# A change to a kernel

A Trainium2 kernel in raw Bass. Each change is traced through the code before it is run; then its result is given, and at the end why.

## The inputs

From the reference program:

~~~python
kernel_name = 'mk_vit_tower_d1_tok_img256_r4_06f017'
~~~

The reference program's inputs, by name, type and shape:

~~~text
x: float32 [32, 3, 64, 64]
L0_tok_W: float32 [64, 768]
L0_tok_b: float32 [64]
L0_attn_ln_g: float32 [64]
L0_attn_ln_b: float32 [64]
L0_attn_w_qkv: float32 [64, 768]
L0_attn_w_out: float32 [256, 64]
L0_attn_b_out: float32 [64]
L0_attn_res_kernel: float32 [8, 1, 33, 1]
L0_ffn_Wg: float32 [64, 8]
L0_ffn_bg: float32 [8]
L0_ffn_W1: float32 [8, 64, 128]
L0_ffn_b1: float32 [8, 128]
L0_ffn_W2: float32 [8, 128, 64]
L0_ffn_b2: float32 [8, 64]
~~~

## The kernel

This version passes the check below. Parts that the changes do not touch are left out, as marked.

~~~python
from contextlib import ExitStack
import numpy as np
import concourse.bass as bass
from concourse import mybir
F32 = mybir.dt.float32
BF16 = mybir.dt.bfloat16
F16 = mybir.dt.float16
ALU = mybir.AluOpType
ACT = mybir.ActivationFunctionType
AX = mybir.AxisListType.X
IMAGES = 32
TOKENS = 16
PADS = 112
ROWS = TOKENS + 1
PER_TILE = 7
TILES = -(-IMAGES // PER_TILE)
D = 64
HEADS = 8
DH = 32
CHUNKS = 6
EXPERTS = 8
HIDDEN = 128
ITERS = 6
EPS = 1e-5
BLOCKS = [min(PER_TILE, IMAGES - PER_TILE * t) for t in range(TILES)]
R = [ROWS * n for n in BLOCKS]
OFF = [ROWS * PER_TILE * t for t in range(TILES)]
RMAX = R[0]
ALL_ROWS = ROWS * IMAGES
C = HEADS * ROWS
WIDE = 128
ALPHA = 3.5
FAR = float(2.0 ** 100)
# ... lines 34 to 36 left out
CST = dict(ident=128, blocks=RMAX, wcol=ROWS, wsym=ROWS, eye=ROWS, selw=PER_TILE, winv=ROWS,
           before=EXPERTS * EXPERTS, farl=RMAX, farr=RMAX)
def starts(widths):
    out, at = {}, 0
    for name, w in widths.items():
        out[name] = (at, at + w)
        at += w
    return out, at
def vit_layer(nc, x_in, p128_in, p65_in, p119_in, b2_in, cst_in, out):
    with ExitStack() as ctx:
        def sb(name, shape, dt=F32):
            return ctx.enter_context(nc.sbuf_tensor(name, shape, dt))
        def sem(name):
            return ctx.enter_context(nc.semaphore(name))
# ... lines 51 to 60 left out
        def v128(name):
            return p128[:, col128[name][0]:col128[name][1]]
        def v65(name, rows=D):
            return p65[0:rows, col65[name][0]:col65[name][1]]
        def v119(name):
            return p119[:, col119[name][0]:col119[name][1]]
        def const(name, rows=128):
            return cst[0:rows, colc[name][0]:colc[name][1]]
        tokw = v128("tokw").rearrange("p (c e) -> p c e", c=CHUNKS)
# ... lines 70 to 88 left out
        zero = sb("zero", [RMAX, HEADS])
# ... lines 90 to 106 left out
        peakd = sb("peakd", [2, 2])
        scale = sb("scale", [RMAX, 1])
        rscale = sb("rscale", [RMAX, 1])
        ones2 = sb("ones2", [2, RMAX])
        bd = sb("bd", [RMAX, TILES, 2, HEADS, WIDE], F16)
        bd2 = sb("bd2", [RMAX, TILES, 2, HEADS, WIDE], F16)
        aT = sb("aT", [RMAX, TILES, 2, HEADS, WIDE], F16)
        a16 = sb("a16", [RMAX, TILES, 2, HEADS, ROWS], F16)
        x16 = sb("x16", [RMAX, TILES, 2, HEADS, ROWS], F16)
        x2_16 = sb("x2_16", [RMAX, TILES, 2, HEADS, ROWS], F16)
        w16 = sb("w16", [RMAX, TILES, 2, HEADS, ROWS], F16)
        blocks16 = sb("blocks16", [RMAX, RMAX], F16)
        ident16 = sb("ident16", [128, 128], F16)
        v3 = sb("v3", [RMAX, TILES, 3, HEADS * D], BF16)
        vrest = sb("vrest", [RMAX, 2, HEADS * D])
        toepbd = sb("toepbd", [RMAX, HEADS, RMAX])
        xm = sb("xm", [RMAX, TILES, HEADS, ROWS])
# ... lines 124 to 140 left out
        ps = ctx.enter_context(nc.psum_tensor("ps", [128, 8, 512], F32))
        def bank(b, rows, cols):
            return ps[0:rows, b, 0:cols]
        B_EMB, B_QK, B_V = 0, 1, 2
        B_COLS, AT_COLS = 0, D
        B_SCORE = 3
        B_XT, B_GRAM = 5, 5
        B_AT = 6
        B_WVO, B_PEAK, B_TOEP = 3, 0, 1
        def B_ITER(t): return 2 + t
        def B_YV(t): return t % 2
        B_ATT, B_FFN, B_MISC, B_UP, B_PICK = 2, 2, 3, 4, 6
        AT_FFN = 3 * D
        x_in_sem = [sem(f"x_loaded{t}") for t in range(TILES)]
        tokw_loaded, wv_loaded, p65_loaded = sem("tokw_loaded"), sem("wv_loaded"), sem("p65_loaded")
        p119_loaded, cst_loaded, ffn_loaded = sem("p119_loaded"), sem("cst_loaded"), sem("ffn_loaded")
        bias_loaded, tokb_loaded = sem("bias_loaded"), sem("tokb_loaded")
        stored = sem("stored")
        wvo_done, emb_done, xt_done, qk_done, v_done = (sem(n) for n in (
            "wvo_done", "emb_done", "xt_done", "qk_done", "v_done"))
        score_done, cols_done, gram_done, at_done = (sem(n) for n in (
            "score_done", "cols_done", "gram_done", "at_done"))
        toep_done, peakT_done, peakb_done = sem("toep_done"), sem("peakT_done"), sem("peakb_done")
        x2_done, prod_done = sem("x2_done"), sem("prod_done")
        yv_done, att_done, zt_done, gate_done = (sem(n) for n in ("yv_done", "att_done", "zt_done", "gate_done"))
        up_done, pickT_done, pickb_done, ffn_done = (sem(n) for n in (
            "up_done", "pickT_done", "pickb_done", "ffn_done"))
        dve_step = sem("dve_step")
        conv_read, base_complete = sem("conv_read"), sem("base_complete")
        setup_done, choose_step = sem("setup_done"), sem("choose_step")
        emb_read, arg_ready, xc_ready = sem("emb_read"), sem("arg_ready"), sem("xc_ready")
        k_ready, score_ready, score_read = sem("k_ready"), sem("score_ready"), sem("score_read")
        a_ready, abd_ready = sem("a_ready"), sem("abd_ready")
        peak_ready, peakd_ready = sem("peak_ready"), sem("peakd_ready")
        ah_ready = sem("ah_ready")
        al_ready = sem("al_ready")
        x_ready, xbd_ready, w_ready, x2l_ready, x2bd_ready = (sem(n) for n in (
            "x_ready", "xbd_ready", "w_ready", "x2l_ready", "x2bd_ready"))
        xh_ready, x2h_ready = sem("xh_ready"), sem("x2h_ready")
        xe_ready, wh_ready = sem("xe_ready"), sem("wh_ready")
        xl_ready, wl_ready = sem("xl_ready"), sem("wl_ready")
        x2bd_act_ready = sem("x2bd_act_ready")
        v_cut, v_cut_step = sem("v_cut"), sem("v_cut_step")
        yv1_ready, yvrest_ready, yv2_ready, yv3_ready = (sem(n) for n in (
            "yv1_ready", "yvrest_ready", "yv2_ready", "yv3_ready"))
        h2_read, arg2_ready, zn_ready = sem("h2_read"), sem("arg2_ready"), sem("zn_ready")
        gate_read, pick_ready, pickT_ready, hidm_ready, res_ready = (sem(n) for n in (
            "gate_read", "pick_ready", "pickT_ready", "hidm_ready", "res_ready"))
        wvo_ready, xnT_ready, qk_ready, v_ready, e_ready = (sem(n) for n in (
            "wvo_ready", "xnT_ready", "qk_ready", "v_ready", "e_ready"))
        cols_ready, gram_read, at_ready = sem("cols_ready"), sem("gram_read"), sem("at_ready")
        zT_ready, hid_ready = sem("zT_ready"), sem("hid_ready")
        xbd_act_ready = sem("xbd_act_ready")
        pool_setup, rstd_ready, rstd2_ready, base_ready, base_step = (sem(n) for n in (
            "pool_setup", "rstd_ready", "rstd2_ready", "base_ready", "base_step"))
        def x_tile(t, c):
            at = CHUNKS * OFF[t] + c * R[t]
            return x_sb[:, at:at + R[t]]
        def blocks(t, ap):
            return ap[:, :, None, :].broadcast_to([R[t], ap.shape[1], BLOCKS[t], ROWS])
        def mask(t, heads=HEADS):
            m = const("blocks", R[t])[:, 0:R[t]].rearrange("p (g c) -> p g c", c=ROWS)
            return m[:, None, :, :].broadcast_to([R[t], heads, BLOCKS[t], ROWS])
        def spread(engine_tt, dst, src, t, n):
            r = slice(0, R[t])
            shape = [R[t], 2 * HEADS, n, ROWS]
            m = blocks16[r, 0:n * ROWS].rearrange("p (g c) -> p g c", c=ROWS)
            return engine_tt(
                dst[r, t, :, :, 0:n * ROWS].rearrange("p s h (g c) -> p (s h) g c", c=ROWS),
                src[r, t].rearrange("p s h c -> p (s h) c")[:, :, None, :].broadcast_to(shape),
                m[:, None, :, :].broadcast_to(shape), ALU.mult)
        def by_image(ap):
            return ap.rearrange("p h (g c) -> p h g c", c=ROWS)
        ACT_BLOCKS = [2] * (TILES - 1) + [1]
        block = ctx.enter_context(nc.Block())
        fills = [("exponent", exponent[:], -0.5), ("xnT", xnT[:], 0.0), ("p65", p65[D:, :], 0.0),
                 ("wvo", wvo[D:, :], 0.0), ("kT", kT[:], 0.0),
                 ("peaks", peaks[:], 0.0), ("ones2", ones2[:], 1.0), ("zero", zero[:], 0.0),
                 ("b2", b2[:], 0.0), ("pickT", pickT[:], 0.0),
                 ("pickTb", pickTb[:], 0.0),
                 ("bd", bd[:, 0:TILES - 1, :, :, RMAX:], 0.0), ("bd", bd[:, TILES - 1, :, :, R[-1]:], 0.0),
                 ("aT", aT[:, 0:TILES - 1, :, :, RMAX:], 0.0), ("aT", aT[:, TILES - 1, :, :, R[-1]:], 0.0),
                 ("v", v[64:RMAX, TILES - 1, :], 0.0), ("base", base[64:RMAX, TILES - 1, :], 0.0),
                 ("bd2", bd2[:, 0:TILES - 1, :, :, RMAX:], 0.0), ("bd2", bd2[:, TILES - 1, :, :, R[-1]:], 0.0),
                 ("zT", zT[D:, :, :], 0.0), ("zT", zT[D:D + 1, :, :], 1.0)]
        def filled(name):
            return max(n + 1 for n, fill in enumerate(fills) if fill[0] == name)
        @block.sync
        def _(sp):
# ... lines 230 to 242 left out
            sp.wait_ge(stored, 16 * TILES)
        @block.gpsimd
        def _(pool):
            def fill(n):
                if n:
                    pool.wait_ge(pool_setup, n)
                nc.gpsimd.memset(fills[n][1], fills[n][2]).then_inc(pool_setup, 1)
            def rstd_of(t):
                r = slice(0, R[t])
                pool.wait_ge(arg_ready, 2 * (t + 1))
                nc.gpsimd.tensor_tensor(rstd[r, t, :], powarg[r, t, :], exponent[r, :],
                                        ALU.pow).then_inc(rstd_ready, 1)
            first = filled("kT")
            for n in range(first):
                fill(n)
            def base_of(t):
                r = slice(0, R[t])
                if t == 0:
                    pool.wait_ge(p119_loaded, 16)
                pool.wait_ge(xc_ready, 2 * (t + 1))
                nc.gpsimd.tensor_tensor(base[r, t, :], h[r, t, :], v119("bout")[r, :],
                                        ALU.add).then_inc(base_step, 1)
                pool.wait_ge(base_step, t + 1)
                nc.gpsimd.tensor_tensor(base[r, t, :], base[r, t, :], h2[r, t, :],
                                        ALU.add).then_inc(base_ready, 1)
            def cut_v(t):
                r = slice(0, R[t])
                pool.wait_ge(v_ready, t + 1)
                nc.gpsimd.tensor_copy(v3[r, t, 0], v[r, t]).then_inc(v_cut_step, 1)
                pool.wait_ge(v_cut_step, 3 * t + 1)
                nc.gpsimd.tensor_tensor(vrest[r, t % 2], v[r, t], v3[r, t, 0], ALU.subtract).then_inc(v_cut_step, 1)
                pool.wait_ge(v_cut_step, 3 * t + 2)
                nc.gpsimd.tensor_copy(v3[r, t, 1], vrest[r, t % 2]).then_inc(v_cut_step, 1)
                pool.wait_ge(v_cut_step, 3 * t + 3)
                nc.gpsimd.tensor_tensor(v3[r, t, 2], vrest[r, t % 2], v3[r, t, 1], ALU.subtract).then_inc(v_cut, 1)
            pool.wait_ge(pool_setup, first)
            rstd_of(0)
            for s in range(TILES + 1):
                if s + 1 < TILES:
                    rstd_of(s + 1)
                if s == 0:
                    for n in range(first, len(fills)):
                        fill(n)
                    pool.wait_ge(pool_setup, len(fills))
                if s >= 1:
                    cut_v(s - 1)
            for t in range(TILES):
                base_of(t)
            def second_x(t, count):
                pool.wait_ge(xh_ready, count)
                nc.gpsimd.tensor_tensor(x16[0:R[t], t, 1], xm[0:R[t], t], x16[0:R[t], t, 0], ALU.subtract
                                        ).then_inc(xl_ready, 1)
            def less_eye(t):
                eye = const("eye", R[t])[:, None, :].broadcast_to([R[t], HEADS, ROWS])
                nc.gpsimd.tensor_tensor(xe[0:R[t], t], xm[0:R[t], t], eye, ALU.subtract).then_inc(xe_ready, 1)
            for t in range(TILES):
                second_x(t, t + 1)
                less_eye(t)
            with pool.Fori(0, ITERS) as it:
                for t in range(TILES):
                    pool.wait_ge(w_ready, it * TILES + (t + 1))
                    nc.gpsimd.tensor_tensor(w16[0:R[t], t, 0], xw[0:R[t], t],
                                            zero[0:R[t], :, None].broadcast_to([R[t], HEADS, ROWS]), ALU.add
                                            ).then_inc(wh_ready, 1)
                    pool.wait_ge(wh_ready, it * TILES + (t + 1))
                    nc.gpsimd.tensor_tensor(w16[0:R[t], t, 1], xw[0:R[t], t], w16[0:R[t], t, 0], ALU.subtract
                                            ).then_inc(wl_ready, 1)
                for t in range(TILES):
# ... lines 311 to 313 left out
            pool.wait_ge(base_ready, TILES)
            nc.gpsimd.tensor_tensor(base[:, :, :], base[:, :, :], conv[:, :, :], ALU.add).then_inc(base_complete, 1)
            def third_yv(t):
                r, p = slice(0, R[t]), t % 2
                pool.wait_ge(yv2_ready, t + 1)
                nc.gpsimd.tensor_tensor(yv3[r, p, 2], yvrest[r, p], yv3[r, p, 1], ALU.subtract
                                        ).then_inc(yv3_ready, 1)
            third_yv(0)
            third_yv(1)
            for t in range(TILES):
                r = slice(0, R[t])
                pool.wait_ge(arg2_ready, t + 1)
                nc.gpsimd.tensor_tensor(rstd[r, t, 0:1], powarg[r, t, 0:1], exponent[r, 0:1],
                                        ALU.pow).then_inc(rstd2_ready, 1)
                if t + 2 < TILES:
                    third_yv(t + 2)
        @block.scalar
        def _(act):
            act.dma_start(p119[:, 0:D], p119_in[:, 0:D]).then_inc(tokb_loaded, 16)
            act.dma_start(cst[:, :], cst_in).then_inc(cst_loaded, 16)
            early, late = slice(0, col65["w1"][0]), slice(col65["w1"][0], n65)
            act.dma_start(p65[0:D, early], p65_in[0:D, early]).then_inc(p65_loaded, 16)
# ... lines 336 to 343 left out
            def turned(t):
                if t == 0:
                    act.wait_ge(p65_loaded, 16)
                    act.wait_ge(pool_setup, filled("xnT"))
                act.wait_ge(xt_done, t + 1)
                cols = slice(OFF[t], OFF[t] + R[t])
                nc.scalar.activation(
                    xnT[0:D, cols].rearrange("p (n s) -> p n s", s=ROWS)[:, :, 1:ROWS],
                    bank(B_XT, D, R[t]).rearrange("p (n s) -> p n s", s=ROWS)[:, :, 1:ROWS],
                    ACT.Identity, bias=ln[:, 1:2], scale=ln[:, 0:1]).then_inc(xnT_ready, 1)
            def q_k_out(t):
                p = t % 2
                if t == 0:
                    act.wait_ge(pool_setup, filled("kT"))
                    act.wait_ge(wvo_done, 1)
                    nc.scalar.copy(wvo[0:D, :], bank(B_WVO, D, HEADS * D)).then_inc(wvo_ready, 1)
                act.wait_ge(qk_done, t + 1)
                if t >= 2:
                    act.wait_ge(score_done, 2 * (t - 1))
                nc.scalar.activation(qT[:, p, :, 0:R[t]],
                                     bank(B_QK, 128, 2 * R[t]).rearrange("p (c n) -> p c n", c=2),
                                     ACT.Copy, scale=DH ** -0.5).then_inc(qk_ready, 1)
                for j in range(4):
                    rows = slice(DH * j, DH * j + DH)
                    nc.scalar.copy(kT[rows, p, :, j, 0:R[t]],
                                   ps[rows, B_QK, 2 * R[t]:4 * R[t]].rearrange("p (c n) -> p c n", c=2)
                                   ).then_inc(qk_ready, 1)
            def v_out(t):
                r = slice(0, R[t])
                act.wait_ge(v_done, t + 1)
                nc.scalar.copy(v[r, t, :], bank(B_V, R[t], HEADS * D)).then_inc(v_ready, 1)
            def softmax_exp(t):
                act.wait_ge(score_ready, t + 1)
                nc.scalar.activation(e[0:R[t], t % 2], score[0:R[t], t % 2], ACT.Exp).then_inc(e_ready, 1)
            def first_a(t):
                act.wait_ge(a_ready, 2 * t + 1)
                nc.scalar.copy(a16[0:R[t], t, 0], a[0:R[t], t]).then_inc(ah_ready, 1)
            def columns_out(t):
                act.wait_ge(cols_done, t + 1)
                nc.scalar.copy(colw[0:BLOCKS[t], t], ps[0:BLOCKS[t], B_COLS, AT_COLS:AT_COLS + C].rearrange(
                    "p (h c) -> p h c", c=ROWS)).then_inc(cols_ready, 1)
            def gram_out(t):
                act.wait_ge(gram_done, t + 1)
                nc.scalar.copy(xm[0:R[t], t], bank(B_GRAM, R[t], C).rearrange(
                    "p (h c) -> p h c", c=ROWS)).then_inc(gram_read, 1)
            def turned_a(t, part):
                if t == 0 and part == 0:
                    act.wait_ge(pool_setup, filled("aT"))
                act.wait_ge(at_done, 2 * t + part + 1)
                nc.scalar.copy(aT[0:R[t], t, part, :, 0:R[t]],
                               ps[0:R[t], B_AT + part, :].bitcast(F16).rearrange("p (h n) -> p h n", h=HEADS)[:, :, 0:R[t]]
                               ).then_inc(at_ready, 1)
            for s in range(TILES + 2):
                if s < TILES:
                    turned(s)
                if s >= 2:
                    columns_out(s - 2)
                    gram_out(s - 2)
                if 1 <= s <= TILES:
                    softmax_exp(s - 1)
                if s >= 2:
                    turned_a(s - 2, 0)
                if s < TILES:
                    q_k_out(s)
                if 1 <= s <= TILES:
                    first_a(s - 1)
                if s >= 2:
                    turned_a(s - 2, 1)
                if s < TILES:
                    v_out(s)
            def spread_last(dst, src, t):
                r = slice(0, R[t])
                for g in range(BLOCKS[t] - ACT_BLOCKS[t], BLOCKS[t]):
                    last = nc.scalar.activation(
                        dst[r, t, :, :, ROWS * g:ROWS * g + ROWS].rearrange("p s h c -> p (s h) c"),
                        src[r, t].rearrange("p s h c -> p (s h) c"), ACT.Copy,
                        scale=const("blocks", R[t])[:, ROWS * g:ROWS * g + 1])
                return last
            def first_x(t, count):
                act.wait_ge(x_ready, count)
                nc.scalar.copy(x16[0:R[t], t, 0], xm[0:R[t], t]).then_inc(xh_ready, 1)
            def spread_x(t, count):
                act.wait_ge(xl_ready, count)
                spread_last(bd, x16, t).then_inc(xbd_act_ready, 1)
            def first_x2(t, count):
                r = slice(0, R[t])
                act.wait_ge(w_ready, count)
                nc.scalar.activation(x2_16[r, t, 0], ps[r, B_ITER(t), 0:C].rearrange("p (h c) -> p h c", c=ROWS),
                                     ACT.Copy, scale=-1.0 / 7.0).then_inc(x2h_ready, 1)
            def spread_x2(t, count):
                act.wait_ge(x2l_ready, count)
                spread_last(bd2, x2_16, t).then_inc(x2bd_act_ready, 1)
            for t in range(TILES):
                first_x(t, t + 1)
                if t >= 1:
                    spread_x(t - 1, t)
            act.wait_ge(toep_done, 1)
            nc.scalar.copy(conv[:, :, :], bank(B_TOEP, RMAX, TILES * D).rearrange("p (t d) -> p t d", t=TILES)
                           ).then_inc(conv_read, 1)
# ... lines 443 to 456 left out
            def first_yv(t):
                act.wait_ge(yv_done, t + 1)
                if t >= 2:
                    act.wait_ge(att_done, t - 1)
                nc.scalar.activation(yv3[0:R[t], t % 2, 0], bank(B_YV(t), R[t], HEADS * D), ACT.Copy,
                                     scale=1.0 / ALPHA).then_inc(yv1_ready, 1)
            def second_yv(t):
                act.wait_ge(yvrest_ready, t + 1)
                nc.scalar.copy(yv3[0:R[t], t % 2, 1], yvrest[0:R[t], t % 2]).then_inc(yv2_ready, 1)
            def gelu(t, half):
                act.wait_ge(up_done, 2 * t + half + 1)
                if t >= 2 and half == 0:
                    act.wait_ge(hidm_ready, 2 * (t - 1))
                nc.scalar.activation(hid[:, t % 2, 4 * half:4 * half + 4, 0:R[t]],
                                     bank(B_UP + half, HIDDEN, 4 * R[t]).rearrange("p (e n) -> p e n", e=4),
                                     ACT.Gelu).then_inc(hid_ready, 1)
            def pick_out(t):
                p = t % 2
                act.wait_ge(pickT_done, t + 1)
                if t >= 2:
                    act.wait_ge(ffn_done, t - 1)
                src = bank(B_MISC, EXPERTS, R[t])
                nc.scalar.copy(pickTb[0:EXPERTS, p, 0:R[t]], src).then_inc(pickT_ready, 1)
                nc.scalar.copy(pickT[0:EXPERTS, p, 0:R[t]], src).then_inc(pickT_ready, 1)
            def z_out(t):
                act.wait_ge(zt_done, t + 1)
                nc.scalar.copy(zT[0:D, t, 0:R[t]], bank(B_MISC, D, R[t])).then_inc(zT_ready, 1)
            def result(t):
                act.wait_ge(ffn_done, t + 1)
                nc.scalar.copy(resT[:, OFF[t]:OFF[t] + R[t]], ps[0:D, B_FFN, AT_FFN:AT_FFN + R[t]]).then_inc(res_ready, 1)
# ... lines 487 to 504 left out
        def _(dve):
            steps = [0]
            def own(instruction):
                steps[0] += 1
                instruction.then_inc(dve_step, 1)
                dve.wait_ge(dve_step, steps[0])
            tt, ts, stt = nc.vector.tensor_tensor, nc.vector.tensor_scalar, nc.vector.scalar_tensor_tensor
            def layernorm_stats(t, src):
                r = slice(0, R[t])
                own(nc.vector.bn_stats(stats[r, t, :], src))
                own(nc.vector.bn_aggr(moments[r, t, :], stats[r, t, :]))
            def masks():
                dve.wait_ge(cst_loaded, 16)
                nc.vector.tensor_copy(farl[:, :], const("farl")).then_inc(setup_done, 1)
                nc.vector.tensor_copy(farr[:, :, :], const("farr")[:, None, :].broadcast_to([128, 4, RMAX])
                                      ).then_inc(setup_done, 1)
                nc.vector.tensor_copy(blocks16[:, :], const("blocks", RMAX)).then_inc(setup_done, 1)
                nc.vector.tensor_copy(ident16[:, :], ident).then_inc(setup_done, 1)
            def other_constants():
                nc.vector.tensor_copy(onehot[:, :, :],
                                      ident[:, 0:EXPERTS][:, :, None].broadcast_to([128, EXPERTS, HIDDEN])).then_inc(setup_done, 1)
                dve.wait_ge(p119_loaded, 16)
                tt(by_image(toepbd[:, :, :]), blocks(0, toep), mask(0), ALU.mult).then_inc(setup_done, 1)
            def embed(t):
                r = slice(0, R[t])
                if t == 0:
                    dve.wait_ge(tokb_loaded, 16)
                dve.wait_ge(emb_done, t + 1)
                tt(h[r, t, :], bank(B_EMB, R[t], D), v119("tokb")[r, :], ALU.add).then_inc(emb_read, 1)
                dve.wait_ge(emb_read, t + 1)
                layernorm_stats(t, h[r, t, :])
                ts(powarg[r, t, 0:1], moments[r, t, 1:2], EPS, None, ALU.add).then_inc(arg_ready, 1)
                ts(powarg[r, t, 1:2], moments[r, t, 1:2], 1.0 + EPS, EPS * EPS, ALU.mult, ALU.add
                   ).then_inc(arg_ready, 1)
            def normalise(t):
                r = slice(0, R[t])
                dve.wait_ge(rstd_ready, t + 1)
                ts(xc[r, t, :], h[r, t, :], moments[r, t, 0:1], rstd[r, t, 1:2], ALU.subtract, ALU.mult
                   ).then_inc(xc_ready, 1)
                ts(h2[r, t, :], h[r, t, :], moments[r, t, 0:1], rstd[r, t, 0:1], ALU.subtract, ALU.mult
                   ).then_inc(xc_ready, 1)
            def scores_out(t):
# ... lines 547 to 557 left out
                own(nc.vector.tensor_reduce(smax[r, p, :], score[r, p], AX, ALU.max))
                tt(score[r, p], score[r, p], smax[r, p, :, None].broadcast_to([R[t], HEADS, ROWS]),
                   ALU.subtract).then_inc(score_ready, 1)
            def softmax(t):
                r = slice(0, R[t])
                p = t % 2
                wcol = const("wcol", R[t])[:, None, :].broadcast_to([R[t], HEADS, ROWS])
                wsym = const("wsym", R[t])[:, None, :].broadcast_to([R[t], HEADS, ROWS])
                dve.wait_ge(e_ready, t + 1)
                own(tt(e[r, p], e[r, p], wcol, ALU.mult))
                own(nc.vector.tensor_reduce(z[r, p, :], e[r, p], AX, ALU.add))
                own(nc.vector.reciprocal(rz[r, p, :], z[r, p, :]))
                own(tt(e[r, p], e[r, p], rz[r, p, :, None].broadcast_to([R[t], HEADS, ROWS]), ALU.mult))
                tt(a[r, t], e[r, p], wsym, ALU.mult).then_inc(a_ready, 1)
                own(nc.vector.tensor_reduce(z[r, p, :], e[r, p], AX, ALU.add))
                nc.vector.tensor_reduce(peaks[r, 0, t:t + 1], z[r, p, :], AX, ALU.max).then_inc(a_ready, 1)
            def spread_a(t):
                r = slice(0, R[t])
                if t == 0:
                    dve.wait_ge(setup_done, 4)
                dve.wait_ge(ah_ready, t + 1)
                tt(a16[r, t, 1], a[r, t], a16[r, t, 0], ALU.subtract).then_inc(al_ready, 1)
                dve.wait_ge(al_ready, t + 1)
                spread(tt, bd, a16, t, BLOCKS[t]).then_inc(abd_ready, 1)
            embed(0)
            masks()
            normalise(0)
            for s in range(TILES + 2):
                if s >= 2:
                    spread_a(s - 2)
                if s + 1 < TILES:
                    embed(s + 1)
                if 1 <= s <= TILES:
                    scores_out(s - 1)
                if s + 1 < TILES:
                    normalise(s + 1)
                if s == 0:
                    other_constants()
                if 1 <= s <= TILES:
                    if s == 1:
                        dve.wait_ge(pool_setup, filled("peaks"))
                    softmax(s - 1)
            def column_peaks(tiles, rows):
                n = len(tiles)
                t0 = tiles[0]
                own(tt(colw[0:rows, t0:t0 + n].rearrange("p t h c -> p (t h) c"),
                       colw[0:rows, t0:t0 + n].rearrange("p t h c -> p (t h) c"),
                       const("winv", rows)[:, None, :].broadcast_to([rows, n * HEADS, ROWS]), ALU.mult))
                own(nc.vector.tensor_reduce(peaks[0:rows, 1, t0:t0 + n],
                                            colw[0:rows, t0:t0 + n].rearrange("p t h c -> p t (h c)"),
                                            AX, ALU.max))
            dve.wait_ge(cols_ready, TILES - 1)
            dve.wait_ge(a_ready, 2 * TILES)
            column_peaks(range(TILES - 1), PER_TILE)
            dve.wait_ge(cols_ready, TILES)
            column_peaks([TILES - 1], BLOCKS[-1])
            nc.vector.tensor_reduce(peak[:, :], peaks[:, :, :], AX, ALU.max).then_inc(peak_ready, 1)
            dve.wait_ge(peakT_done, 1)
            own(nc.vector.tensor_reduce(peak2[:, :], bank(B_PEAK, 2, RMAX), AX, ALU.max))
            ts(peakd[:, :], ident[0:2, 0:2], peak2[:, 0:1], None, ALU.mult).then_inc(peakd_ready, 1)
            dve.wait_ge(peakb_done, 1)
            own(nc.vector.tensor_reduce(scale[:, :], bank(B_PEAK, RMAX, 2), AX, ALU.mult))
            own(nc.vector.reciprocal(rscale[:, :], scale[:, :]))
            def new_x(t, count):
                r = slice(0, R[t])
                prod = ps[r, B_ITER(t), C:2 * C].rearrange("p (h c) -> p h c", c=ROWS)
                dve.wait_ge(prod_done, count)
                stt(xm[r, t], xm[r, t], 13.0 / 4.0, prod, ALU.mult, ALU.add).then_inc(x_ready, 1)
            def spread_x(t, count):
                dve.wait_ge(xl_ready, count)
                spread(tt, bd, x16, t, BLOCKS[t] - ACT_BLOCKS[t]).then_inc(xbd_ready, 1)
            def new_w(t, count):
                r = slice(0, R[t])
                dve.wait_ge(x2_done, count)
                dve.wait_ge(xe_ready, count)
                stt(xw[r, t], ps[r, B_ITER(t), 0:C].rearrange("p (h c) -> p h c", c=ROWS), 2.0 / 49.0, xe[r, t],
                    ALU.mult, ALU.subtract).then_inc(w_ready, 1)
            def second_x2(t, count):
                r = slice(0, R[t])
                dve.wait_ge(x2h_ready, count)
                stt(x2_16[r, t, 1], ps[r, B_ITER(t), 0:C].rearrange("p (h c) -> p h c", c=ROWS), -1.0 / 7.0,
                    x2_16[r, t, 0], ALU.mult, ALU.subtract).then_inc(x2l_ready, 1)
            def spread_x2(t, count):
                dve.wait_ge(x2l_ready, count)
                spread(tt, bd2, x2_16, t, BLOCKS[t] - ACT_BLOCKS[t]).then_inc(x2bd_ready, 1)
            dve.wait_ge(gram_read, TILES)
            dve.wait_ge(at_done, 2 * TILES)
# ... lines 645 to 667 left out
            def rest_of_yv(t):
                r = slice(0, R[t])
                p = t % 2
                dve.wait_ge(yv1_ready, t + 1)
                if t >= 2:
                    dve.wait_ge(yv3_ready, t - 1)
                stt(yvrest[r, p], bank(B_YV(t), R[t], HEADS * D), 1.0 / ALPHA, yv3[r, p, 0], ALU.mult, ALU.subtract
                    ).then_inc(yvrest_ready, 1)
            def attention_out(t):
                r = slice(0, R[t])
                dve.wait_ge(att_done, t + 1)
                nc.vector.tensor_reduce(att[r], bank(B_ATT, R[t], 3 * D).rearrange("p (j d) -> p d j", j=3),
                                        AX, ALU.add).then_inc(h2_read, 1)
                dve.wait_ge(h2_read, t + 1)
                if t == 0:
                    dve.wait_ge(base_complete, 1)
                own(tt(h2[r, t, :], base[r, t, :], att[r], ALU.add))
                layernorm_stats(t, h2[r, t, :])
                ts(powarg[r, t, 0:1], moments[r, t, 1:2], EPS, None, ALU.add).then_inc(arg2_ready, 1)
            def normalise_h2(t):
                r = slice(0, R[t])
                dve.wait_ge(rstd2_ready, t + 1)
                ts(zn[r, t, :], h2[r, t, :], moments[r, t, 0:1], rstd[r, t, 0:1], ALU.subtract, ALU.mult
                   ).then_inc(zn_ready, 1)
            def choose(t):
# ... lines 693 to 699 left out
                tied = ahead[r, 1]
                tt(ahead[r, 0], other, mine, ALU.is_gt).then_inc(choose_step, 1)
                own(tt(tied, other, mine, ALU.is_equal))
                own(tt(tied, tied, const("before", R[t]).rearrange("p (e j) -> p e j", e=EXPERTS), ALU.mult))
# ... lines 704 to 707 left out
            def pick_hidden(t, half):
                p = t % 2
                dve.wait_ge(pickb_done, 2 * t + half + 1)
                dve.wait_ge(hid_ready, 2 * t + half + 1)
                if t >= 2:
                    dve.wait_ge(ffn_done, t - 1)
                tt(hidm[:, p, 4 * half:4 * half + 4, 0:R[t]], hid[:, p, 4 * half:4 * half + 4, 0:R[t]],
                   bank(B_PICK + half, HIDDEN, 4 * R[t]).rearrange("p (e n) -> p e n", e=4), ALU.mult
                   ).then_inc(hidm_ready, 1)
# ... lines 717 to 730 left out
        def _(pe):
            mm = nc.tensor.matmul
            def parts_product(out, stationary, moving):
                steps = [(stationary[:, i], moving[:, j]) for i in range(stationary.shape[1])
                         for j in range(moving.shape[1])]
                for i, (lhsT, rhs) in enumerate(steps):
                    last = mm(out, lhsT, rhs, start=(i == 0), stop=(i == len(steps) - 1))
                return last
            def w_v_w_out():
                pe.wait_ge(wv_loaded, 16)
                for c in range(2):
                    last = mm(ps[0:D, B_WVO, c * 4 * D:(c + 1) * 4 * D], wvT[:, c, :], woutbd[:, c, :],
                              start=True, stop=True)
                last.then_inc(wvo_done, 1)
            def embed(t):
                pe.wait_ge(x_in_sem[t], 16)
                if t == 0:
                    pe.wait_ge(tokw_loaded, 16)
                if t >= 1:
                    pe.wait_ge(emb_read, t)
                if t >= 4:
                    pe.wait_ge(cols_ready, t - 3)
                for c in range(CHUNKS):
                    last = mm(bank(B_EMB, R[t], D), x_tile(t, c), tokw[:, c, :],
                              start=(c == 0), stop=(c == CHUNKS - 1))
                last.then_inc(emb_done, 1)
            def turn(t):
                pe.wait_ge(xc_ready, 2 * t + 1)
                if t == 0:
                    pe.wait_ge(cst_loaded, 16)
                if t >= 3:
                    pe.wait_ge(gram_read, t - 2)
                nc.tensor.transpose(bank(B_XT, D, R[t]), xc[0:R[t], t, :], ident[0:R[t], 0:R[t]]
                                    ).then_inc(xt_done, 1)
            def project(t):
# ... lines 766 to 772 left out
                for c in range(4):
                    last = mm(ps[:, B_QK, c * R[t]:(c + 1) * R[t]], wqk[:, c, :], cols, start=True, stop=True)
                last.then_inc(qk_done, 1)
                if t == 0:
                    w_v_w_out()
                    pe.wait_ge(wvo_ready, 1)
                if t >= 1:
                    pe.wait_ge(v_ready, t)
                mm(bank(B_V, R[t], HEADS * D), cols, wvo[:, :], start=True, stop=True).then_inc(v_done, 1)
            def scores(t):
                p = t % 2
                pe.wait_ge(qk_ready, 5 * (t + 1))
                if t == 0:
                    pe.wait_ge(setup_done, 2)
                for c in range(2):
                    if t >= 1:
                        pe.wait_ge(score_read, 2 * (t - 1) + c + 1)
                    out = bank(B_SCORE + c, R[t], 4 * R[t])
                    mm(out.rearrange("p (h n) -> p h n", h=4), farl[:, 0:R[t]], farr[:, :, 0:R[t]],
                       start=True, stop=False)
                    mm(out.rearrange("p (h n) -> p h n", h=4), qT[:, p, c, 0:R[t]], kT[:, p, c, :, 0:R[t]],
                       start=False, stop=True).then_inc(score_done, 1)
            def gram(t):
                r = slice(0, R[t])
                pe.wait_ge(a_ready, 2 * t + 1)
                pe.wait_ge(emb_read, min(t + 4, TILES))
                mm(ps[0:BLOCKS[t], B_COLS, AT_COLS:AT_COLS + C], const("selw", R[t])[:, 0:BLOCKS[t]],
                   a[r, t].rearrange("p h c -> p (h c)"), start=True, stop=True).then_inc(cols_done, 1)
                if t == 0:
                    pe.wait_ge(pool_setup, filled("bd"))
                if t >= 1:
                    pe.wait_ge(gram_read, t)
                pe.wait_ge(xnT_ready, min(t + 3, TILES))
                pe.wait_ge(abd_ready, t + 1)
                for k in range(HEADS):
                    last = parts_product(ps[:, B_GRAM, k * ROWS:(k + 1) * ROWS], bd[r, t, :, k],
                                         a16[r, t, :, k])
                last.then_inc(gram_done, 1)
            def turn_a(t):
                r = slice(0, R[t])
                for part in range(2):
                    if t >= 1:
                        pe.wait_ge(at_ready, 2 * (t - 1) + part + 1)
                    out16 = ps[:, B_AT + part, :].bitcast(F16).rearrange("p (h n) -> p h n", h=HEADS)
                    for k in range(HEADS):
                        last = nc.tensor.transpose(out16[:, k, 0:R[t]], bd[r, t, part, k, :], ident16[r, r])
                    last.then_inc(at_done, 1)
            def convolution(heads):
                for k in heads:
                    last = mm(bank(B_TOEP, RMAX, TILES * D).rearrange("p (t d) -> p t d", t=TILES),
                              toepbd[:, k, :], v[:, :, k * D:(k + 1) * D], start=(k == 0), stop=(k == HEADS - 1))
                return last
            embed(0)
            for s in range(TILES + 2):
                if s < TILES:
                    turn(s)
                if s + 1 < TILES:
                    embed(s + 1)
                if 1 <= s <= TILES:
                    scores(s - 1)
                if s == TILES:
                    pe.wait_ge(setup_done, 6)
                    pe.wait_ge(v_ready, TILES)
                    pe.wait_ge(qk_ready, 5 * TILES)
                    convolution(range(4))
                if s >= 2:
                    gram(s - 2)
                    turn_a(s - 2)
                if s < TILES:
                    project(s)
            pe.wait_ge(peak_ready, 1)
            nc.tensor.transpose(bank(B_PEAK, 2, RMAX), peak[:, :], ident[0:RMAX, 0:RMAX]
                                ).then_inc(peakT_done, 1)
            pe.wait_ge(peakd_ready, 1)
            mm(bank(B_PEAK, RMAX, 2), ones2[:, :], peakd[:, :], start=True, stop=True).then_inc(peakb_done, 1)
            convolution(range(4, HEADS)).then_inc(toep_done, 1)
            pe.wait_ge(at_ready, 2 * TILES)
            pe.wait_ge(pool_setup, filled("bd2"))
            with pe.Fori(0, ITERS) as it:
                for t in range(TILES):
                    r = slice(0, R[t])
                    pe.wait_ge(xbd_ready, it * TILES + (t + 1))
                    pe.wait_ge(xbd_act_ready, it * TILES + (t + 1))
                    for k in range(HEADS):
                        last = parts_product(ps[:, B_ITER(t), k * ROWS:(k + 1) * ROWS],
                                             bd[r, t, :, k], x16[r, t, :, k])
                    last.then_inc(x2_done, 1)
                for t in range(TILES):
                    r = slice(0, R[t])
                    pe.wait_ge(wl_ready, it * TILES + (t + 1))
                    pe.wait_ge(x2bd_ready, it * TILES + (t + 1))
                    pe.wait_ge(x2bd_act_ready, it * TILES + (t + 1))
                    for k in range(HEADS):
                        last = parts_product(ps[:, B_ITER(t), C + k * ROWS:C + (k + 1) * ROWS],
                                             bd2[r, t, :, k], w16[r, t, :, k])
                    last.then_inc(prod_done, 1)
            def x_times_v(t):
                r = slice(0, R[t])
# ... lines 871 to 877 left out
                for k in range(HEADS):
                    last = parts_product(ps[:, B_YV(t), k * D:(k + 1) * D], bd[r, t, :, k],
                                         v3[r, t, :, k * D:(k + 1) * D])
                last.then_inc(yv_done, 1)
            def a_times(t):
                r = slice(0, R[t])
                pe.wait_ge(yv3_ready, t + 1)
                if t >= 1:
                    pe.wait_ge(h2_read, t)
                if t >= 2:
                    pe.wait_ge(res_ready, t - 1)
                steps = [(k, i) for k in range(HEADS) for i in range(2)]
                for n, (k, i) in enumerate(steps):
                    last = mm(bank(B_ATT, 128, 3 * D).rearrange("p (j d) -> p j d", j=3), aT[r, t, i, k],
                              yv3[r, t % 2, :, k * D:(k + 1) * D], start=(n == 0), stop=(n == len(steps) - 1))
                last.then_inc(att_done, 1)
            def turn_z(t):
                pe.wait_ge(zn_ready, t + 1)
                if t >= 1:
                    pe.wait_ge(pickT_ready, 2 * t)
                nc.tensor.transpose(bank(B_MISC, D, R[t]), zn[0:R[t], t, :], ident[0:R[t], 0:R[t]]
                                    ).then_inc(zt_done, 1)
            def gates(t):
                if t == 0:
                    pe.wait_ge(bias_loaded, 32)
                    pe.wait_ge(ffn_loaded, 32)
                    pe.wait_ge(pool_setup, filled("zT"))
                pe.wait_ge(zT_ready, t + 1)
                mm(bank(B_MISC, R[t], EXPERTS), zT[:, t, 0:R[t]], wg, start=True, stop=True
                   ).then_inc(gate_done, 1)
            def up(t, half):
                if t >= 1:
                    pe.wait_ge(hid_ready, 2 * (t - 1) + half + 1)
                for k in range(4):
                    last = mm(ps[:, B_UP + half, k * R[t]:(k + 1) * R[t]], w1[:, 4 * half + k, :],
                              zT[:, t, 0:R[t]], start=True, stop=True)
                last.then_inc(up_done, 1)
            def turn_picks(t):
                pe.wait_ge(pick_ready, t + 1)
                nc.tensor.transpose(bank(B_MISC, EXPERTS, R[t]), pick[0:R[t], t, :], ident[0:R[t], 0:R[t]]
                                    ).then_inc(pickT_done, 1)
            def picks(t):
                pe.wait_ge(pickT_ready, 2 * t + 1)
                for half in range(2):
                    if t >= 1:
                        pe.wait_ge(hidm_ready, 2 * (t - 1) + half + 1)
                    for k in range(4):
                        last = mm(ps[:, B_PICK + half, k * R[t]:(k + 1) * R[t]], onehot[:, 4 * half + k, :],
                                  pickTb[:, t % 2, 0:R[t]], start=True, stop=True)
                    last.then_inc(pickb_done, 1)
            def down(t):
                out = ps[0:D, B_FFN, AT_FFN:AT_FFN + R[t]]
                pe.wait_ge(h2_read, min(t + 2, TILES))
                mm(out, h2[0:R[t], t, :], ident[0:R[t], 0:R[t]], start=True, stop=False)
                pe.wait_ge(pickT_ready, 2 * t + 2)
                mm(out, b2[:, :], pickT[:, t % 2, 0:R[t]], start=False, stop=False)
                for k in range(EXPERTS):
                    if k % 4 == 0:
                        pe.wait_ge(hidm_ready, 2 * t + k // 4 + 1)
                    last = mm(out, w2[:, k, :], hidm[:, t % 2, k, 0:R[t]], start=False, stop=(k == EXPERTS - 1))
                last.then_inc(ffn_done, 1)
            x_times_v(0)
            x_times_v(1)
# ... lines 941 to 985 left out
def pack(rows, widths, parts):
    cols, n = starts(widths)
    out = np.zeros((rows, n), np.float32)
    for name, (lo, hi) in cols.items():
        out[:len(parts[name]), lo:hi] = parts[name]
    return out
def kernel(x, L0_tok_W, L0_tok_b, L0_attn_ln_g, L0_attn_ln_b, L0_attn_w_qkv, L0_attn_w_out, L0_attn_b_out,
# ... lines 993 to 1026 left out
    args = [nc.dram_tensor(f"{n}_dram", a.shape, F32, kind="ExternalInput").ap() for n, a in arrays.items()]
    out = nc.dram_tensor("out_dram", [D, ALL_ROWS], F32, kind="ExternalOutput").ap()
# ... lines 1029 to 1033 left out
~~~

## The check

Each version is built for the chip and then run in the instruction-level simulator with its race detector on. The run must end, and the outputs must be finite and agree with the reference within bounds. A version can fail by a data race, a semaphore race, a deadlock, NaN or inf, wrong values, a read of memory that it has not written, or a refusal by the build. The simulator fills memory that was never written with NaN and refuses most reads of bytes that still belong to an earlier tile. The race detector takes semaphore waits and drains, with what follows from them, as order. Queue order serves between TensorE's matmuls and transposes, except in the row-tile case below; on another engine it does not order a compute instruction's write after an earlier compute instruction's read, whatever the distance. It also counts as data races, when nothing orders them, two engines on one PSUM bank and 32-partition quadrant, reads included; two matmuls from different row tiles of one tiling mode into one bank and quadrant; and two Pool instructions in which different Q7 cores both read or both write the same 16 partitions, the cores being counted from each operand's start partition. A wait on an engine's compute instruction covers its earlier compute instructions. Most reads of SBUF or PSUM bytes last written under another tensor's name are refused, padding included.

## Change 1, to the kernel above

~~~diff
--- before.py
+++ after.py
@@ -173,6 +173,7 @@
         a_ready, abd_ready = sem("a_ready"), sem("abd_ready")
         peak_ready, peakd_ready = sem("peak_ready"), sem("peakd_ready")
         ah_ready = sem("ah_ready")
+        abd_act_ready = sem("abd_act_ready")
         al_ready = sem("al_ready")
         x_ready, xbd_ready, w_ready, x2l_ready, x2bd_ready = (sem(n) for n in (
             "x_ready", "xbd_ready", "w_ready", "x2l_ready", "x2bd_ready"))
@@ -267,12 +268,13 @@
                                         ALU.add).then_inc(base_ready, 1)
             def cut_v(t):
                 r = slice(0, R[t])
+                no_v = zero[r, 0:1].broadcast_to([R[t], HEADS * D])
                 pool.wait_ge(v_ready, t + 1)
-                nc.gpsimd.tensor_copy(v3[r, t, 0], v[r, t]).then_inc(v_cut_step, 1)
+                nc.gpsimd.tensor_tensor(v3[r, t, 0], v[r, t], no_v, ALU.add).then_inc(v_cut_step, 1)
                 pool.wait_ge(v_cut_step, 3 * t + 1)
                 nc.gpsimd.tensor_tensor(vrest[r, t % 2], v[r, t], v3[r, t, 0], ALU.subtract).then_inc(v_cut_step, 1)
                 pool.wait_ge(v_cut_step, 3 * t + 2)
-                nc.gpsimd.tensor_copy(v3[r, t, 1], vrest[r, t % 2]).then_inc(v_cut_step, 1)
+                nc.gpsimd.tensor_tensor(v3[r, t, 1], vrest[r, t % 2], no_v, ALU.add).then_inc(v_cut_step, 1)
                 pool.wait_ge(v_cut_step, 3 * t + 3)
                 nc.gpsimd.tensor_tensor(v3[r, t, 2], vrest[r, t % 2], v3[r, t, 1], ALU.subtract).then_inc(v_cut, 1)
             pool.wait_ge(pool_setup, first)
@@ -378,6 +380,19 @@
             def first_a(t):
                 act.wait_ge(a_ready, 2 * t + 1)
                 nc.scalar.copy(a16[0:R[t], t, 0], a[0:R[t], t]).then_inc(ah_ready, 1)
+            def spread_last(dst, src, t):
+                r = slice(0, R[t])
+                for g in range(BLOCKS[t] - ACT_BLOCKS[t], BLOCKS[t]):
+                    last = nc.scalar.activation(
+                        dst[r, t, :, :, ROWS * g:ROWS * g + ROWS].rearrange("p s h c -> p (s h) c"),
+                        src[r, t].rearrange("p s h c -> p (s h) c"), ACT.Copy,
+                        scale=const("blocks", R[t])[:, ROWS * g:ROWS * g + 1])
+                return last
+            def spread_a(t):
+                if t == 0:
+                    act.wait_ge(cst_loaded, 16)
+                act.wait_ge(al_ready, t + 1)
+                spread_last(bd, a16, t).then_inc(abd_act_ready, 1)
             def columns_out(t):
                 act.wait_ge(cols_done, t + 1)
                 nc.scalar.copy(colw[0:BLOCKS[t], t], ps[0:BLOCKS[t], B_COLS, AT_COLS:AT_COLS + C].rearrange(
@@ -397,11 +412,12 @@
                 if s < TILES:
                     turned(s)
                 if s >= 2:
+                    spread_a(s - 2)
+                if 1 <= s <= TILES:
+                    softmax_exp(s - 1)
+                if s >= 2:
                     columns_out(s - 2)
                     gram_out(s - 2)
-                if 1 <= s <= TILES:
-                    softmax_exp(s - 1)
-                if s >= 2:
                     turned_a(s - 2, 0)
                 if s < TILES:
                     q_k_out(s)
@@ -411,14 +427,6 @@
                     turned_a(s - 2, 1)
                 if s < TILES:
                     v_out(s)
-            def spread_last(dst, src, t):
-                r = slice(0, R[t])
-                for g in range(BLOCKS[t] - ACT_BLOCKS[t], BLOCKS[t]):
-                    last = nc.scalar.activation(
-                        dst[r, t, :, :, ROWS * g:ROWS * g + ROWS].rearrange("p s h c -> p (s h) c"),
-                        src[r, t].rearrange("p s h c -> p (s h) c"), ACT.Copy,
-                        scale=const("blocks", R[t])[:, ROWS * g:ROWS * g + 1])
-                return last
             def first_x(t, count):
                 act.wait_ge(x_ready, count)
                 nc.scalar.copy(x16[0:R[t], t, 0], xm[0:R[t], t]).then_inc(xh_ready, 1)
@@ -578,7 +586,7 @@
                 dve.wait_ge(ah_ready, t + 1)
                 tt(a16[r, t, 1], a[r, t], a16[r, t, 0], ALU.subtract).then_inc(al_ready, 1)
                 dve.wait_ge(al_ready, t + 1)
-                spread(tt, bd, a16, t, BLOCKS[t]).then_inc(abd_ready, 1)
+                spread(tt, bd, a16, t, BLOCKS[t] - ACT_BLOCKS[t]).then_inc(abd_ready, 1)
             embed(0)
             masks()
             normalise(0)
@@ -804,6 +812,7 @@
                     pe.wait_ge(gram_read, t)
                 pe.wait_ge(xnT_ready, min(t + 3, TILES))
                 pe.wait_ge(abd_ready, t + 1)
+                pe.wait_ge(abd_act_ready, t + 1)
                 for k in range(HEADS):
                     last = parts_product(ps[:, B_GRAM, k * ROWS:(k + 1) * ROWS], bd[r, t, :, k],
                                          a16[r, t, :, k])
@@ -830,11 +839,11 @@
                     embed(s + 1)
                 if 1 <= s <= TILES:
                     scores(s - 1)
-                if s == TILES:
+                if s == TILES + 1:
                     pe.wait_ge(setup_done, 6)
                     pe.wait_ge(v_ready, TILES)
                     pe.wait_ge(qk_ready, 5 * TILES)
-                    convolution(range(4))
+                    convolution(range(3))
                 if s >= 2:
                     gram(s - 2)
                     turn_a(s - 2)
@@ -845,7 +854,7 @@
                                 ).then_inc(peakT_done, 1)
             pe.wait_ge(peakd_ready, 1)
             mm(bank(B_PEAK, RMAX, 2), ones2[:, :], peakd[:, :], start=True, stop=True).then_inc(peakb_done, 1)
-            convolution(range(4, HEADS)).then_inc(toep_done, 1)
+            convolution(range(3, HEADS)).then_inc(toep_done, 1)
             pe.wait_ge(at_ready, 2 * TILES)
             pe.wait_ge(pool_setup, filled("bd2"))
             with pe.Fori(0, ITERS) as it:
~~~

### Trace

**Step 1. The hunks in order.**
- New semaphore `abd_act_ready`.
- `cut_v` on Pool: both `tensor_copy` calls become `tensor_tensor(..., no_v, ALU.add)` with `no_v` from `zero[r, 0:1]`. It touches `v3`, `vrest`, `v`, `zero`.
- ACT: `spread_last` moves up unchanged. New `spread_a(t)` waits `cst_loaded`, `al_ready`, writes the last blocks of `bd` from `a16`, and increments `abd_act_ready`.
- ACT loop: `spread_a(s - 2)` comes after `turned(s)`, then `softmax_exp(s - 1)`, and only then `columns_out(s - 2)`, `gram_out(s - 2)`.
- DVE `spread_a` writes only `BLOCKS[t] - ACT_BLOCKS[t]` blocks of `bd`.
- PE `gram` gains `pe.wait_ge(abd_act_ready, t + 1)`.
- PE: the first part of the convolution moves from `s == TILES` to `s == TILES + 1` and has heads 0-2. The second part has heads 3-7. Bank 1.

Sizes: TILES = 5, BLOCKS = 7,7,7,7,4, R = 119 four times, then 68, C = 136.

**Step 2. Is `zero` written before `cut_v` reads it?** `fills` has kT at index 4, so `first` = 5, and "zero" is index 7. At s = 0 the rest are filled and `pool.wait_ge(pool_setup, len(fills))` follows. `cut_v(0)` runs at s = 1. All operands are in SBUF and start at partition 0, so each Q7 core stays on its own 16 partitions. The broadcast is [R, 512], matching `v[r, t]`. Adding 0 to a float keeps its value, and the output dtype still cuts it to BF16. The increments of `v_cut_step` stay at three per tile. This hunk holds.

**Step 3. Does the split of `bd` cover every block once?** For t = 0, DVE writes g = 0..4 (columns 0-84) and ACT writes g = 5, 6 (85-118). For t = 4, DVE writes g = 0..2 and ACT g = 3 (51-67). Pool fills from column 119, or 68 for the last tile. The three ranges are disjoint. ACT's scale column is `const("blocks", R[t])[:, 17g:17g+1]`, the same mask DVE uses. It is a [P,1] F32 operand, already used this way by the later `spread_x`. `cst_loaded` is waited at t = 0.

Does ACT see both halves of `a16`? `al_ready` t + 1 covers half 1, and DVE had waited `ah_ready` before it, so half 0 is covered too. PE waits both `abd_ready` and `abd_act_ready` before reading `bd`; `turn_a` follows on the same queue.

**Step 4. Can the later overwrites of `bd` meet PE reads?** ACT's `spread_x(0)` waits `xl_ready`, reached through `x_ready`, which DVE raises after `dve.wait_ge(at_done, 2 * TILES)`, partly followed by left-out lines. ACT itself waits `at_done` 10 in `turned_a(4, 1)`. That closes the ACT side.

**Step 5. Does the new ACT order deadlock?** At s = 2, ACT `spread_a(0)` needs `al_ready` 1. DVE step 2 gives it after `ah_ready` 1, which is ACT step 1. `softmax_exp(1)` needs DVE `scores_out(1)`, after DVE `embed(3)`. PE step 2 issues `embed(3)` and `scores(1)` before `gram(0)`, with nothing pending from ACT's `columns_out(0)`. At s = 3, PE `turn(3)` needs `gram_read` 1 and `embed(4)` needs `cols_ready` 1, both from ACT step 2. At s = 5 no PE wait ahead of `scores` depends on a later ACT instruction. No cycle appears in the printed lines.

**Step 6. Which waits order `columns_out` against the next write of bank 0?** `gram(t)` writes `ps[0:BLOCKS[t], B_COLS, 64:200]` after only `a_ready` 2t + 1 and `emb_read`. The `gram_read` wait comes after that matmul. `columns_out(t - 1)` reads the same columns, so each tile needs an outside edge.
- t = 1: PE `embed(4)` waited `cols_ready` 1. Ordered.
- t = 2: `turn(4)` waited `gram_read` 2, raised by `gram_out(1)`, which follows `columns_out(1)`. Ordered.
- t = 3: PE `scores(4)` waited `qk_ready` 25, from ACT step 4's `q_k_out(4)`, after `columns_out(2)`. Ordered.
- t = 4: the read in question is `columns_out(3)`, in ACT step 5.

**Step 7. Is anything left for t = 4?** PE cannot have waited for `columns_out(3)` before `gram(3)`, because that copy needs `cols_done` 4. The PE waits from there to the t = 4 matmul are:
- rest of `gram(3)`: `gram_read` 3 (ACT step 4), `xnT_ready` 5 (step 4), `abd_ready` 4, and `abd_act_ready` 4, raised by `spread_a(3)`, which now stands before `columns_out(3)`;
- `turn_a(3)`: `at_ready` 5 and 6, from `turned_a(2, ...)`, step 4;
- the moved convolution: `setup_done` 6, `v_ready` 5, `qk_ready` 25, all no later than ACT step 4;
- `gram(4)`: `a_ready` 9 and `emb_read` 5.

`a_ready` 9 comes from DVE `softmax(4)`, which waited `e_ready` 5, raised by `softmax_exp(4)`. Before the change that exponential followed `columns_out(3)` on ACT, so the wait covered the read. Now `softmax_exp(4)` precedes it, and covers nothing after itself.

Could the left-out part of `scores_out` help? `scores_out(4)` raises `score_ready` 5, which `softmax_exp(4)` needs. A wait there on the later `columns_out(3)` would be a cycle. The omitted part of `project(4)` precedes `gram(3)`. Neither can supply the edge.

**Step 8. Do the two accesses conflict?** ACT reads partitions 0-6 of bank 0, columns 64-199. PE writes partitions 0-3 of the same columns. They overlap in bytes, and in bank and quadrant. The PSUM page of the Trainium skill says that a TensorE write with a ScalarE access on one bank and quadrant is a collision that hardware does not arbitrate. The write could also replace `colw` values of tile 3.

**Step 9. The remaining places.** Bank 5: `gram(4)` waits `gram_read` 4 before its product, so `gram_out(3)` is safe. Bank 1: the convolution starts after `qk_ready` 25, so the last reads of `B_QK` are over. The heads 0-2 and 3-7 form one group of eight with `start` at k = 0, and no printed matmul between them writes bank 1. The peak matmuls use bank 0, after `peak_ready`, which follows `cols_ready` 5. Buffer `e` is protected by `score_ready`, raised after DVE's reads two tiles earlier.

**Step 10. Weighing.** One fault was found: the reorder removes the only edge from `columns_out(3)` to the selection matmul of `gram(4)`. The order is missing in the wait graph on every schedule, though timing may separate the accesses. No build refusal, deadlock or NaN source was found ahead of it. The forecast is a data race on PSUM bank 0 between ACT's read and PE's write.

Verdict before the run: it fails with a data race (chance of passing: 6 in 100).

### Result

The version failed with a data race.

~~~text
PsumBankConflict: PSUM bank conflict (core 0): PE WRITE(ps) and the earlier Activation READ(ps) both use PSUM bank 0, partitions 0-31, and nothing orders them: the earlier instruction is Activation instruction #74 and engine PE is only synchronized with Activation instructions through #73.
Prior Instruction I-417 : ACT TensorCopy wait:S[cols_done]>=4 out=[dt.float32@colw_set+408:[[680, 7], [1, 136]]] in=[dt.float32@ps_set+64:[[4096, 7], [1, 136]]]  update:S[cols_ready]++1
Current Instruction I-1483 :  PE Matmult wait:S[emb_read]>=5 out=[dt.float32@ps_set+64:[[4096, 4], [1, 136]]] in=[dt.float32@a_set+544:[[680, 68], [1, 136]], dt.float32@cst_set+298:[[624, 68], [1, 4]]] start_tensor_calc=True stop_tensor_calc=True tile_size=(128, 32) tile_position=(0, 0)  update:S[cols_done]++1
~~~

## Trying a fix

Step 7 found this fault. `cols_done` 4 marks `columns_out(3)`; the four-row Matmult waiting `emb_read` 5 is `gram(4)`'s selection. Activation #73 fits `softmax_exp(4)` and #74 the copy after it. The matmul needs `cols_ready` t, which counts `columns_out(t - 1)`.

~~~diff
--- before.py
+++ after.py
@@ -805,4 +805,6 @@
                 pe.wait_ge(a_ready, 2 * t + 1)
                 pe.wait_ge(emb_read, min(t + 4, TILES))
+                if t >= 1:
+                    pe.wait_ge(cols_ready, t)
                 mm(ps[0:BLOCKS[t], B_COLS, AT_COLS:AT_COLS + C], const("selw", R[t])[:, 0:BLOCKS[t]],
                    a[r, t].rearrange("p h c -> p (h c)"), start=True, stop=True).then_inc(cols_done, 1)
~~~

At t = 4 the matmul waits for `cols_ready` 4, the increment of the reading copy itself. The new risk is a deadlock, but `columns_out(3)` needs only `cols_done` 4 and `score_ready` 5, whose matmuls PE issues one step earlier; the other tiles follow the same pattern. Increments of `cols_ready` all come in order from ACT. What remains is a second fault hidden behind the first, perhaps in the left-out lines. Chance of passing: 91 in 100.

The patched version passed the check.

The pass confirms that this wait closes the reported gap and adds no deadlock; the patched version was not run on a chip. It cures the fault and adds no new order at tiles 1 to 3. At tile 4 the selection matmul can no longer overlap the copy. Moving `pe.wait_ge(gram_read, t)` ahead of it would also do. "needs only `cols_done` 4 and `score_ready` 5" is false: `spread_a(3)`, ahead on ACT, also needs `al_ready` 4, which closes no cycle.

## Why change 1 failed

The deciding rule is in the check's text and the skill's PSUM page: two engines on one bank and quadrant need an order. Before the change `softmax_exp(4)` stood after `columns_out(3)`, so the wait on its result covered the copy. The page says that colliding reads mostly return wrong data, so the hazard is real. DVE's softmax chain may separate the accesses in time, but guarantees nothing.

The trace in hindsight. The forecast was right, and step 7 decided it. The recount of steps 6 and 7 agrees that tiles 1 to 3 were ordered and only tile 4 was open. Step 7 touched left-out lines of `scores_out` and `project`, but excluded them by a cycle and by queue position; the message settles that they supply no edge. The pass of the patched version supports the closures of steps 2 to 5 and 9 for the simulator only.

To carry over. When a change reorders instructions on one engine, check for each access moved later, in PSUM or SBUF, which waits of the next conflicting access on another engine had covered it only through an instruction that used to follow it. Do this for every tile, since here only the last tile lost its order.
